# Reordering the Vector engine's steps in the attention stage and splitting the denominator reciprocal from the division

A Trainium2 kernel in raw Bass, reviewed for correctness before it was run.

## The reference

~~~python
import numpy as np
import jax
import jax.numpy as jnp
def _softmax(x, axis=-1):
    return jax.nn.softmax(x, axis=axis)
def _gelu(x):
    return jax.nn.gelu(x, approximate=True)
def _silu(x):
    return jax.nn.silu(x)
def _sigmoid(x):
    return jax.nn.sigmoid(x)
def _layernorm(x, axis=-1, eps=1e-05):
    m = jnp.mean(x, axis=axis, keepdims=True)
    v = jnp.var(x, axis=axis, keepdims=True)
    return (x - m) / jnp.sqrt(v + eps)
def _scatter_add(tgt, idx, src, axis=0):
    return tgt.at[idx].add(src)
def _segment_sum(src, seg, n):
    return jax.ops.segment_sum(src, seg, n)
kernel_name = 'mk_macaron_d1_jaxref_r8_2b5938'
def setup_inputs(seed: int=0):
    np.random.seed(seed)
    _w = jnp.asarray
    def _L0_attn_setup():
        import jax, jax.numpy as jnp
        import numpy as np
        N_HEADS = 16
        CHUNK = 128
        def _phi(x):
            return jax.nn.elu(x) + 1.0
        key = jax.random.key(seed)
        ks = jax.random.split(key, 5)
        d = 128
        scale = (2.0 / (d + d)) ** 0.5
        W = lambda k: jax.random.normal(k, (d, d), jnp.float32) * scale
        return {'x': jax.random.normal(ks[0], (4, 512, d), jnp.float32), 'Wq': W(ks[1]), 'bq': jnp.zeros((d,), jnp.float32), 'Wk': W(ks[2]), 'bk': jnp.zeros((d,), jnp.float32), 'Wv': W(ks[3]), 'bv': jnp.zeros((d,), jnp.float32), 'Wo': W(ks[4]), 'bo': jnp.zeros((d,), jnp.float32)}
    _L0_attn_in = _L0_attn_setup()
    def _L0_ffn_setup():
        import jax, jax.numpy as jnp
        import numpy as np
        EPS = float(jnp.finfo(jnp.float32).eps)
        TOP_K = 2
        def rmsnorm(x, w):
            return x * jax.lax.rsqrt(jnp.mean(x * x, axis=-1, keepdims=True) + EPS) * w
        B, T, D_IN, D_MODEL, D_FF, D_OUT, E = (8, 128, 128, 128, 512, 128, 8)
        STD = 0.02
        key = jax.random.key(seed)
        ks = jax.random.split(key, 8)
        return {'s': jax.random.normal(ks[0], (B, T, D_IN), dtype=jnp.float32), 'W_in': STD * jax.random.normal(ks[1], (D_MODEL, D_IN), dtype=jnp.float32), 'in_norm_w': jnp.ones((D_MODEL,), dtype=jnp.float32), 'Wr': STD * jax.random.normal(ks[2], (E, D_MODEL), dtype=jnp.float32), 'expert_bias': jnp.zeros((E,), dtype=jnp.float32), 'Wg': STD * jax.random.normal(ks[3], (E, D_FF, D_MODEL), dtype=jnp.float32), 'Wu': STD * jax.random.normal(ks[4], (E, D_FF, D_MODEL), dtype=jnp.float32), 'Wd': STD * jax.random.normal(ks[5], (E, D_MODEL, D_FF), dtype=jnp.float32), 'enorm_w': jnp.ones((E, D_MODEL), dtype=jnp.float32), 'out_norm_w': jnp.ones((D_MODEL,), dtype=jnp.float32), 'W_out': STD * jax.random.normal(ks[6], (D_OUT, D_MODEL), dtype=jnp.float32)}
    _L0_ffn_in = _L0_ffn_setup()
    _d = {'L0_attn_x': _L0_attn_in['x'], 'L0_attn_Wq': _L0_attn_in['Wq'], 'L0_attn_bq': _L0_attn_in['bq'], 'L0_attn_Wk': _L0_attn_in['Wk'], 'L0_attn_bk': _L0_attn_in['bk'], 'L0_attn_Wv': _L0_attn_in['Wv'], 'L0_attn_bv': _L0_attn_in['bv'], 'L0_attn_Wo': _L0_attn_in['Wo'], 'L0_attn_bo': _L0_attn_in['bo'], 'L0_ffn_W_in': _L0_ffn_in['W_in'], 'L0_ffn_in_norm_w': _L0_ffn_in['in_norm_w'], 'L0_ffn_Wr': _L0_ffn_in['Wr'], 'L0_ffn_expert_bias': _L0_ffn_in['expert_bias'], 'L0_ffn_Wg': _L0_ffn_in['Wg'], 'L0_ffn_Wu': _L0_ffn_in['Wu'], 'L0_ffn_Wd': _L0_ffn_in['Wd'], 'L0_ffn_enorm_w': _L0_ffn_in['enorm_w'], 'L0_ffn_out_norm_w': _L0_ffn_in['out_norm_w'], 'L0_ffn_W_out': _L0_ffn_in['W_out']}
    _x0 = _d['L0_attn_x']
    _d['L0_attn_x'] = jax.random.normal(jax.random.fold_in(jax.random.key(seed), 1), (8, 1024, 128), dtype=_x0.dtype)
    del _x0
    return _d
def reference(L0_attn_x, L0_attn_Wq, L0_attn_bq, L0_attn_Wk, L0_attn_bk, L0_attn_Wv, L0_attn_bv, L0_attn_Wo, L0_attn_bo, L0_ffn_W_in, L0_ffn_in_norm_w, L0_ffn_Wr, L0_ffn_expert_bias, L0_ffn_Wg, L0_ffn_Wu, L0_ffn_Wd, L0_ffn_enorm_w, L0_ffn_out_norm_w, L0_ffn_W_out):
    def _L0_attn_ref(x, Wq, bq, Wk, bk, Wv, bv, Wo, bo):
        import jax, jax.numpy as jnp
        import numpy as np
        N_HEADS = 16
        CHUNK = 128
        def _phi(x):
            return jax.nn.elu(x) + 1.0
        b, s, dm = x.shape
        h = N_HEADS
        d = dm // h
        def proj(W, bias):
            y = x @ W.T + bias
            return y.reshape(b, s, h, d).transpose(0, 2, 1, 3).reshape(b * h, s, d)
        q = _phi(proj(Wq, bq))
        k = _phi(proj(Wk, bk))
        v = proj(Wv, bv)
        C = CHUNK
        n = s // C
        to_chunks = lambda t: t.reshape(b * h, n, C, d).transpose(1, 0, 2, 3)
        qc, kc, vc = (to_chunks(q), to_chunks(k), to_chunks(v))
        mask = jnp.tril(jnp.ones((C, C), bool))
        def step(carry, inp):
            S, z = carry
            qi, ki, vi = inp
            scores = jnp.einsum('bqd,bkd->bqk', qi, ki)
            scores = jnp.where(mask, scores, jnp.zeros((), scores.dtype))
            num = jnp.einsum('bqk,bkd->bqd', scores, vi) + jnp.einsum('bqd,bde->bqe', qi, S)
            kcum = jnp.cumsum(ki, axis=1) + z[:, None, :]
            den = jnp.sum(qi * kcum, axis=-1, keepdims=True)
            out = num / den
            S2 = S + jnp.einsum('bkd,bke->bde', ki, vi)
            z2 = z + ki.sum(axis=1)
            return ((S2, z2), out)
        init = (jnp.zeros((b * h, d, d), x.dtype), jnp.zeros((b * h, d), x.dtype))
        _, outs = jax.lax.scan(step, init, (qc, kc, vc))
        out = outs.transpose(1, 0, 2, 3).reshape(b, h, s, d).transpose(0, 2, 1, 3).reshape(b, s, dm)
        return out @ Wo.T + bo
    def _L0_ffn_ref(s, W_in, in_norm_w, Wr, expert_bias, Wg, Wu, Wd, enorm_w, out_norm_w, W_out):
        import jax, jax.numpy as jnp
        import numpy as np
        EPS = float(jnp.finfo(jnp.float32).eps)
        TOP_K = 2
        def rmsnorm(x, w):
            return x * jax.lax.rsqrt(jnp.mean(x * x, axis=-1, keepdims=True) + EPS) * w
        B, T, _ = s.shape
        x = s.reshape(B * T, -1)
        h = rmsnorm(x @ W_in.T, in_norm_w)
        logits = h @ Wr.T
        _, idx = jax.lax.top_k(logits + expert_bias, TOP_K)
        sel = jnp.take_along_axis(logits, idx, axis=-1)
        g_topk = jax.nn.softmax(sel, axis=-1)
        N = logits.shape[0]
        gates = jnp.zeros_like(logits).at[jnp.arange(N)[:, None], idx].set(g_topk)
        out = jnp.zeros_like(h)
        for e in range(Wg.shape[0]):
            gate = jax.nn.silu(h @ Wg[e].T)
            up = h @ Wu[e].T
            oe = rmsnorm(gate * up @ Wd[e].T, enorm_w[e])
            out = out + gates[:, e:e + 1] * oe
        s_hat = rmsnorm(out, out_norm_w) @ W_out.T
        return s_hat.reshape(B, T, -1)
    x = L0_attn_x
    x = x + 0.5 * _L0_ffn_ref(_layernorm(x, axis=-1), L0_ffn_W_in, L0_ffn_in_norm_w, L0_ffn_Wr, L0_ffn_expert_bias, L0_ffn_Wg, L0_ffn_Wu, L0_ffn_Wd, L0_ffn_enorm_w, L0_ffn_out_norm_w, L0_ffn_W_out)
    x = x + _L0_attn_ref(_layernorm(x, axis=-1), L0_attn_Wq, L0_attn_bq, L0_attn_Wk, L0_attn_bk, L0_attn_Wv, L0_attn_bv, L0_attn_Wo, L0_attn_bo)
    x = x + 0.5 * _L0_ffn_ref(_layernorm(x, axis=-1), L0_ffn_W_in, L0_ffn_in_norm_w, L0_ffn_Wr, L0_ffn_expert_bias, L0_ffn_Wg, L0_ffn_Wu, L0_ffn_Wd, L0_ffn_enorm_w, L0_ffn_out_norm_w, L0_ffn_W_out)
    return x
_drawn_inputs = setup_inputs
def setup_inputs(seed=0):
    import zlib
    import numpy as np
    out = dict(_drawn_inputs(seed))
    spreads = {'L0_attn_bq': (0.0, 0.1),
     'L0_attn_bk': (0.0, 0.1),
     'L0_attn_bv': (0.0, 0.1),
     'L0_attn_bo': (0.0, 0.1),
     'L0_ffn_in_norm_w': (1.0, 0.2),
     'L0_ffn_expert_bias': (0.0, 0.1),
     'L0_ffn_enorm_w': (1.0, 0.2),
     'L0_ffn_out_norm_w': (1.0, 0.2)}
    factors = {}
    for name, (base, spread) in spreads.items():
        noise = np.random.default_rng([zlib.crc32(name.encode()), seed]).standard_normal(out[name].shape)
        drawn = base * np.exp(spread * noise) if base else spread * noise
        out[name] = jnp.asarray(drawn.astype(out[name].dtype))
    for name, factor in factors.items():
        out[name] = (out[name] * factor).astype(out[name].dtype)
    return out
~~~

## The kernel before

This version passed the check below.

Parts that the change does not touch are left out, as marked.

~~~python
from contextlib import ExitStack
import concourse.bass as bass
import concourse.mybir as mybir
import numpy as np
F32, F32R, BF16, I32 = mybir.dt.float32, mybir.dt.float32r, mybir.dt.bfloat16, mybir.dt.int32
ALU, ACT, AX = mybir.AluOpType, mybir.ActivationFunctionType, mybir.AxisListType
P = 128
BATCH, SEQ = 8, 1024
TILES = BATCH * SEQ // P
FIRST = 2
QUAD = 4
GROUPS = TILES // QUAD
EXPERTS, TOP, FF = 8, 2, 512
CHUNKS = FF // P
SLOT_TILES = TILES * TOP + EXPERTS
HEADS, HD = 16, 8
HV = HD + 1
PAIR_QUADS = TOP * TILES // 4
CHUNK_TILES = SEQ // P
KV = HEADS * HV * HD
LN_EPS = 1e-5
RMS_EPS = float(np.finfo(np.float32).eps)
ROW = P + 4
BACK = 4
OUT_ROWS = TOP * TILES * P
SCATTER_LAG = 7
# ... lines 27 to 32 left out
THIRDS = [(0, 6 * HV * HD), (6 * HV * HD, 11 * HV * HD), (11 * HV * HD, KV)]
def least(a, b):
    return a if not isinstance(a, int) else min(a, b)
def staggered(engine, count, unroll, steps, before=None, back=2):
    most = max(lag for lag, _ in steps)
    depth = -(-(most + back) // unroll) * unroll
# ... lines 39 to 57 left out
def build(nc, d):
    with ExitStack() as ctx:
        def sb(name, shape, dt=F32):
            return ctx.enter_context(nc.sbuf_tensor(name, shape, dt))
        def sem(name):
            return ctx.enter_context(nc.semaphore(name))
# ... lines 64 to 75 left out
        ones = sb("ones", [P, P])
        head_mask = sb("head_mask", [P, HEADS * HV])
        iota_col = sb("iota_col", [P, SLOT_TILES])
        iota_bf = sb("iota_bf", [P, SLOT_TILES], BF16)
# ... lines 80 to 129 left out
        phi = sb("phi", [P, 4, 2 * P])
        v_one = sb("v_one", [P, 4, HEADS * HV])
        kv = sb("kv", [P, 2, KV])
        bqkv, bias_rest = kv[:, 0, 0:3 * P], kv[:, 1, 0:3 * P]
        intra = sb("intra", [P, 2, HEADS * HV])
        q_t = sb("q_t", [P, 4, P])
        state = sb("state", [P, 4, HEADS * HV])
        recip_den = sb("recip_den", [P, 2, HEADS])
        att = sb("att", [P, 2, P])
        att_t = sb("att_t", [P, 2, P])
        psum = ctx.enter_context(nc.psum_tensor("psum", [P, 8, 512], F32))
        h_dram = nc.dram_tensor("h_dram", [TILES * P, P], F32, kind="Internal").ap()
        out_dram = nc.dram_tensor("out_dram", [OUT_ROWS + SLOT_TILES * P, ROW], F32, kind="Internal").ap()
# ... lines 143 to 177 left out
        SMALL_LOADS = [(w_in, "w_in"), (w_out, "w_out"), (wo, "wo"), (wr, "wr"), (wqkv, "wqkv"),
# ... lines 179 to 182 left out
        ROW_LOADS = [(enorm, "enorm"), (rbias, "rbias"), (bo, "bo")]
        N_LOADS = len(SMALL_LOADS) + len(ROW_LOADS) + 1
        @block.sync
        def _(sp):
# ... lines 187 to 196 left out
            def ffn(layer, stage):
                off = layer * GROUPS
                def store_h(i, u):
                    sp.wait_ge(h_scaled, off + i + 1)
                    sp.dma_start(h_dram[bass.ds(i * (QUAD * P), QUAD * P), :].rearrange("(k p) m -> p k m", p=P),
                                 h[:, u, :, :]).then_inc(h_stored[u], 16)
                staggered(sp, GROUPS, 2, [(0, store_h)])
                for p in range(2):
                    sp.wait_ge(h_stored[p], 8 * (off + GROUPS))
# ... lines 206 to 217 left out
                if layer == 0:
                    staggered(sp, GROUPS, BACK, [(0, load_back)], back=4)
                else:
                    staggered(sp, GROUPS, BACK, [(0, load_back), (10, store_x)])
                end_stage(sp, stage + 3)
            ffn(0, 2)
# ... lines 224 to 227 left out
        def _(pe):
            end_stage(pe, 1)
            def ffn(layer, stage):
# ... lines 231 to 250 left out
                def router(i, u):
# ... lines 252 to 256 left out
                    last.then_inc(logits_done, 1)
                staggered(pe, GROUPS, 2, [(3, turn_ln), (4, product_in), (6, turn_h), (7, router)])
                end_stage(pe, stage)
                pe.wait_ge(route_pe, layer * 2 + 1)
# ... lines 261 to 273 left out
                pe.matmul(psum[:, 2, 0:SLOT_TILES], hot_place[:, 0, :], hot_row[:, 0, :],
                          start=True, stop=False, skip_group_check=True).then_inc(route_act, 1)
                staggered(pe, PAIR_QUADS, 2, [(0, place)])
                end_stage(pe, stage + 1)
                pe.wait_ge(experts_loaded, 48)
# ... lines 279 to 301 left out
                def down(i, u):
# ... lines 303 to 308 left out
                    last.then_inc(down_done, 1)
                staggered(pe, SLOT_TILES, 4, [(0, turn_slots), (1, gate_and_up), (2, down)], before=read_experts)
                end_stage(pe, stage + 2)
                def turn_mix(i, u):
# ... lines 313 to 317 left out
                def product_out(i, u):
# ... lines 319 to 323 left out
                    last.then_inc(y_done, 1)
                staggered(pe, GROUPS, 2, [(6, product_out), (5, turn_mix)])
                end_stage(pe, stage + 3)
            def attention():
# ... lines 328 to 343 left out
                def add_state(i, u):
                    wait(pe, state_ready, i)
                    pe.wait_ge(phi_ready, i + 1)
                    pe.matmul(psum[:, 5, 0:HEADS * HV], phi[:, u % 4, P:2 * P], v_one[:, u % 4, :],
                              start=(u == 0), stop=(u == CHUNK_TILES - 1), skip_group_check=True).then_inc(state_done, 1)
                def sums(i, u):
                    pe.wait_ge(kv_ready, i + 1)
# ... lines 351 to 353 left out
                def read_state(i, u):
                    pe.wait_ge(q_t_ready, i + 1)
                    wait(pe, state_ready, i)
                    wait(pe, total_done, i)
                    pe.matmul(psum[:, 7, 0:HEADS * HV], q_t[:, u % 4, :], state[:, (u + 3) % 4, :], start=True, stop=True).then_inc(inter_done, 1)
                def turn_att(i, u):
                    pe.wait_ge(att_ready, i + 1)
# ... lines 361 to 363 left out
                def product_o(i, u):
# ... lines 365 to 367 left out
                    pe.matmul(psum[:, 0, 0:P], att_t[:, u % 2, :], wo[:, :], start=True, stop=True).then_inc(o_done, 1)
                staggered(pe, TILES, CHUNK_TILES, [(20, turn_att), (15, turn_q), (15, sums), (10, turn_ln), (11, product_qkv),
                                                   (15, add_state), (18, read_state), (21, product_o)])
                end_stage(pe, 6)
# ... lines 372 to 375 left out
        def _(act_e):
            end_stage(act_e, 1)
            def ffn(layer, stage):
# ... lines 379 to 396 left out
                def keep_h_t(i, u):
                    act_e.wait_ge(h_turned, off + i + 1)
                    wait(act_e, logits_done, off + i - 1)
                    act_e.activation(h_t[:, u, :], psum[:, 4 + u, :], ACT.Copy, scale=in_norm[:, 0:1]).then_inc(h_t_ready, 1)
                staggered(act_e, GROUPS, 2, [(4, square_h), (3, keep_ln_t), (6, keep_h_t), (0, root_variance)])
                end_stage(act_e, stage)
                act_e.wait_ge(route_exp, 2 * layer + 1)
# ... lines 404 to 412 left out
                act_e.wait_ge(route_pe, 2 * layer + 2)
                staggered(act_e, PAIR_QUADS, 2, [(0, hot_rows)])
                end_stage(act_e, stage + 1)
                n0 = layer * SLOT_TILES
# ... lines 417 to 435 left out
                def square_slots(i, u):
                    act_e.wait_ge(down_done, n0 + i + 1)
                    wait(act_e, scattered[u], 4 * (n0 + i) - 4 * u)
                    act_e.activation(slot_sq[:, u, :], psum[:, 5 + u % 2, 0:P], ACT.Square,
                                     accum_out=slot_out[:, u, P:P + 1]).then_inc(slot_sumsq, 1)
                staggered(act_e, SLOT_TILES, 4, [(0, keep_slot_ht), (0, fetch_up), (1, silu_gate), (2, square_slots)],
                          before=read_experts, back=4)
                end_stage(act_e, stage + 2)
# ... lines 444 to 457 left out
                def keep_mix_t(i, u):
                    act_e.wait_ge(mix_turned, off + i + 1)
                    wait(act_e, y_done, off + i - 1)
                    act_e.activation(h_t[:, u % 2, :], psum[:, u % 2, :], ACT.Copy, scale=out_norm[:, 0:1]).then_inc(mix_t_ready, 1)
                staggered(act_e, GROUPS, BACK, [(3, square_mix), (0, root_back), (5, keep_mix_t)])
                end_stage(act_e, stage + 3)
            def attention():
                def root_variance(i, u):
                    if u == 0:
                        act_e.wait_ge(a_stats, i + CHUNK_TILES)
                        wait(act_e, a_rstd, i)
                        act_e.activation(std[:, :, :], mean_var[:, :, :, 1], ACT.Sqrt, bias=eps_ln[:, 0:1]).then_inc(a_std, CHUNK_TILES)
                def keep_ln_t(i, u):
                    act_e.wait_ge(a_turned, i + 1)
# ... lines 472 to 474 left out
                def normalise(i, u):
                    q, k = u // QUAD, u % QUAD
                    act_e.wait_ge(a_shift, i - u + CHUNK_TILES)
                    wait(act_e, a_turned, i - 7)
                    act_e.activation(ln[:, q, k, :], x[:, bass.ds(i, 1), :].rearrange("p a m -> p (a m)"),
                                     ACT.Identity, scale=rstd[:, q, k:k + 1], bias=shift[:, q, k:k + 1]).then_inc(a_normed, 1)
                def elu_parts(i, u):
# ... lines 482 to 486 left out
                    wait(act_e, kv_ready, i - 3)
                    act_e.activation(v_one[:, u % 4, :].rearrange("p (h e) -> p h e", h=HEADS)[:, :, 0:HD],
                                     psum[:, 1, 2 * P:3 * P].rearrange("p (h d) -> p h d", h=HEADS), ACT.Copy).then_inc(a_exps, 1)
                def keep_q_t(i, u):
                    act_e.wait_ge(q_turned, i + 1)
                    wait(act_e, inter_done, i - 3)
                    act_e.activation(q_t[:, u % 4, :], psum[:, 6, 0:P], ACT.Copy).then_inc(q_t_ready, 1)
                def keep_att_t(i, u):
                    act_e.wait_ge(att_turned, i + 1)
                    wait(act_e, o_done, i - 1)
                    act_e.activation(att_t[:, u % 2, :], psum[:, 6, 0:P], ACT.Copy).then_inc(att_t_ready, 1)
                staggered(act_e, TILES, CHUNK_TILES, [(20, keep_att_t), (12, elu_parts), (15, keep_q_t), (10, keep_ln_t),
                                                      (9, normalise), (8, root_variance)])
                end_stage(act_e, 6)
# ... lines 501 to 504 left out
        def _(pool):
            pool.memset(slot_out[:, :, :], 0.0)
            end_stage(pool, 1)
            def ffn(layer, stage):
                off = layer * GROUPS
                def normalise(i, u):
# ... lines 511 to 515 left out
                    pool.tensor_tensor(ln[:, u, :, :], ln[:, u, :, :],
                                       rstd[:, u, :].unsqueeze(2).broadcast_to([P, QUAD, P]), ALU.mult).then_inc(normed, 1)
                staggered(pool, GROUPS, 2, [(1, normalise)])
                end_stage(pool, stage)
                def hot_rows(j, u):
# ... lines 521 to 524 left out
                pool.wait_ge(route_pe, 2 * layer + 2)
                staggered(pool, PAIR_QUADS, 2, [(0, hot_rows)])
                end_stage(pool, stage + 1)
                n0 = layer * SLOT_TILES
# ... lines 529 to 535 left out
                def scatter(i, u):
# ... lines 537 to 539 left out
                    pool.indirect_dma_start(out=out_dram[:, :],
                                            out_offset=bass.IndirectOffsetOnAxis(ap=scatter_now[:, u:u + 1], axis=0),
                                            in_=slot_out[:, u, :], in_offset=None).then_inc(scattered[u], 16)
                staggered(pool, SLOT_TILES, 4, [(0, gather), (SCATTER_LAG, scatter)])
                for u in range(4):
                    pool.wait_ge(scattered[u], 4 * (n0 + SLOT_TILES))
                end_stage(pool, stage + 2)
                def scale_first(i, u):
                    pool.wait_ge(back_step, 2 * (off + i) + 2)
                    wait(pool, mixed, off + i - 1)
                    pool.tensor_tensor(scaled_first[:, u % 2, :, :], back[:, u, 0, :, 0:P],
                                       back_scale[:, u % 2, 0, :].unsqueeze(2).broadcast_to([P, QUAD, P]), ALU.mult).then_inc(first_scaled, 1)
                staggered(pool, GROUPS, BACK, [(1, scale_first)])
                end_stage(pool, stage + 3)
            def attention():
                def products(i, u):
                    pool.wait_ge(phi_ready, i + 1)
                    wait(pool, sums_done, 3 * i - 3)
                    k = phi[:, u % 4, P:2 * P].rearrange("p (h d) -> p h d", h=HEADS)
                    v = v_one[:, u % 4, :].rearrange("p (h e) -> p h e", h=HEADS)
                    pool.tensor_tensor(kv[:, u % 2, :].rearrange("p (h e d) -> p h e d", h=HEADS, e=HV),
                                       k.unsqueeze(2).broadcast_to([P, HEADS, HV, HD]),
                                       v.unsqueeze(3).broadcast_to([P, HEADS, HV, HD]), ALU.mult).then_inc(kv_ready, 1)
                def add_bo(i, u):
                    pool.wait_ge(a_normed, i + 1)
                    xt = x[:, bass.ds(i, 1), :].rearrange("p a m -> p (a m)")
                    pool.tensor_tensor(xt, xt, bo[:, :], ALU.add).then_inc(bo_added, 1)
                def halve(i, u):
                    pool.wait_ge(read_done, 3 * i + 3)
                    pairs = read[:, u % 2, :].rearrange("p (n d) -> p n d", d=HD)
                    pool.tensor_tensor(pairs[:, :, 0:HD // 2], pairs[:, :, 0:HD // 2], pairs[:, :, HD // 2:HD], ALU.add).then_inc(halved, 1)
                staggered(pool, TILES, CHUNK_TILES, [(17, halve), (14, products), (14, add_bo)])
                end_stage(pool, 6)
            ffn(0, 2)
# ... lines 574 to 576 left out
        def _(dve):
# ... lines 578 to 604 left out
            def ffn(layer, stage):
                off = layer * GROUPS
                def statistics(i, u):
                    if layer == 0 and isinstance(i, int) and i in (0, FIRST):
                        dve.wait_ge(first_loaded if i == 0 else rest_loaded, 16)
# ... lines 610 to 616 left out
                    last.then_inc(stats_done, 1)
                def reciprocals(i, u):
                    dve.wait_ge(std_ready, off + i + 1)
                    wait(dve, normed, off + i - 1)
# ... lines 621 to 629 left out
                def keep_logits(i, u):
                    dve.wait_ge(logits_done, off + i + 1)
                    dve.tensor_copy(logits[:, bass.ds(i * QUAD, QUAD), :].rearrange("p k e -> p (k e)"),
                                    psum[:, 6 + u, 0:QUAD * EXPERTS]).then_inc(logits_kept, 1)
                staggered(dve, GROUPS, 2, [(5, scale_h), (1, reciprocals), (0, statistics), (8, keep_logits)])
                end_stage(dve, stage)
                def then(instruction):
# ... lines 637 to 647 left out
                    if e:
                        last = dve.tensor_tensor(beats[:, :, e, 0:e], scratch[:, :, 0:e],
                                                 scratch[:, :, e:e + 1].broadcast_to([P, TILES, e]), ALU.is_ge)
                    if e < EXPERTS - 1:
                        n = EXPERTS - 1 - e
                        last = dve.tensor_tensor(beats[:, :, e, e + 1:EXPERTS], scratch[:, :, e + 1:EXPERTS],
                                                 scratch[:, :, e:e + 1].broadcast_to([P, TILES, n]), ALU.is_gt)
                then(last)
                then(dve.tensor_reduce(slot_of[:, :, :], beats[:, :, :, :], AX.X, ALU.add))
                then(dve.tensor_scalar(picked[:, :, :], slot_of[:, :, :], float(TOP) - 0.5, None, ALU.is_lt))
                then(dve.tensor_scalar(scratch[:, :, :], picked[:, :, :], -1.0, 1e30, ALU.add, ALU.mult))
                then(dve.tensor_tensor(scratch[:, :, :], scratch[:, :, :], logits[:, :, :], ALU.add))
                then(dve.tensor_reduce(per_token[:, 0, :], scratch[:, :, :], AX.X, ALU.max))
                dve.tensor_tensor(scratch[:, :, :], scratch[:, :, :], over_experts(per_token[:, 0, :]),
                                  ALU.subtract).then_inc(route_exp, 1)
                dve.tensor_reduce(picks_here[:, :], picked[:, :, :].rearrange("p t e -> p e t"), AX.X, ALU.add).then_inc(route_pe, 1)
                dve.wait_ge(route_exp, 2 * layer + 2)
                then(dve.tensor_reduce(per_token[:, 0, :], gates[:, :, :], AX.X, ALU.add))
                then(dve.reciprocal(per_token[:, 1, :], per_token[:, 0, :]))
                then(dve.tensor_tensor(gates[:, :, :], gates[:, :, :], over_experts(per_token[:, 1, :]), ALU.mult))
                dve.wait_ge(route_act, 2 * layer + 1)
                then(dve.tensor_copy(counts[:, :], psum[:, 1, 0:EXPERTS]))
                then(dve.tensor_scalar(row_tmp[:, 0:TILES], iota_col[:, 0:TILES], float(P), None, ALU.mult))
                then(dve.tensor_tensor(over, counts[:, :].unsqueeze(2).broadcast_to([P, EXPERTS, TILES]),
                                       row_tmp[:, 0:TILES].unsqueeze(1).broadcast_to([P, EXPERTS, TILES]), ALU.is_gt))
                then(dve.tensor_reduce(tile_count[:, :], over, AX.X, ALU.add))
                then(dve.tensor_tensor_scan(tile_end[:, :], ones[:, 0:EXPERTS], tile_count[:, :], 0.0, ALU.mult, ALU.add))
                then(dve.tensor_tensor(first_slot[:, :], tile_end[:, :], tile_count[:, :], ALU.subtract))
                then(dve.scalar_tensor_tensor(out=first_slot[:, :], in0=first_slot[:, :], scalar=float(P),
                                              in1=psum[:, 0, 0:EXPERTS], op0=ALU.mult, op1=ALU.add))
                for e in range(EXPERTS):
                    last = dve.tensor_tensor_scan(slot_of[:, :, e], ones[:, 0:TILES], picked[:, :, e],
                                                  first_slot[:, e:e + 1], ALU.mult, ALU.add)
                then(last)
                then(dve.tensor_tensor(slot_of[:, :, :], slot_of[:, :, :], picked[:, :, :], ALU.subtract))
                then(dve.tensor_tensor(slot_of[:, :, :], slot_of[:, :, :], picked[:, :, :], ALU.mult))
                then(dve.tensor_reduce(pair_slot[:, 1, :], slot_of[:, :, :], AX.X, ALU.max))
                then(dve.tensor_reduce(per_token[:, 0, :], slot_of[:, :, :], AX.X, ALU.add))
                then(dve.tensor_tensor(pair_slot[:, 0, :], per_token[:, 0, :], pair_slot[:, 1, :], ALU.subtract))
                then(dve.tensor_tensor(scratch[:, :, :], slot_of[:, :, :], over_experts(pair_slot[:, 1, :]), ALU.is_equal))
                then(dve.tensor_tensor(scratch[:, :, :], scratch[:, :, :], gates[:, :, :], ALU.mult))
                then(dve.tensor_reduce(pair_gate[:, 1, :], scratch[:, :, :], AX.X, ALU.add))
                then(dve.tensor_tensor(scratch[:, :, :], gates[:, :, :], scratch[:, :, :], ALU.subtract))
                then(dve.tensor_reduce(pair_gate[:, 0, :], scratch[:, :, :], AX.X, ALU.add))
                then(dve.tensor_copy(pair_int[:, 0, :, :], pair_slot[:, :, :]))
                then(dve.tensor_scalar(pair_int[:, 1, :, :], pair_int[:, 0, :, :], P - 1, None, ALU.bitwise_and))
                then(dve.tensor_copy(pair_place[:, :, :], pair_int[:, 1, :, :]))
                then(dve.tensor_tensor(pair_tile[:, :, :], pair_slot[:, :, :], pair_place[:, :, :], ALU.subtract))
                then(dve.tensor_scalar(pair_tile[:, :, :], pair_tile[:, :, :], 1.0 / P, None, ALU.mult))
                then(dve.tensor_tensor(ended, tile_end[:, :].unsqueeze(1).broadcast_to([P, SLOT_TILES, EXPERTS]),
                                       iota_col[:, :].unsqueeze(2).broadcast_to([P, SLOT_TILES, EXPERTS]), ALU.is_le))
                then(dve.tensor_reduce(row_tmp[:, :], ended, AX.X, ALU.add))
                then(dve.tensor_scalar(row_tmp[:, :], row_tmp[:, :], float(EXPERTS - 1), float(P), ALU.min, ALU.mult))
                then(dve.tensor_copy(tile_expert[:, 3:3 + SLOT_TILES], row_tmp[:, :]))
                dve.memset(hot_place[:, 0, :], 0.0)
                dve.memset(hot_row[:, 0, :], 0.0).then_inc(route_pe, 1)
                dve.wait_ge(route_act, 2 * layer + 2)
                slots = pair_place[:, :, :].rearrange("p w t -> p (w t)")
                tiles = pair_tile[:, :, :].rearrange("p w t -> p (w t)")
                def one_hots(j, u):
                    wait(dve, hot_used, layer * PAIR_QUADS + j - 1)
                    for k in range(3):
                        last = dve.tensor_scalar(hot_tile[:, u, k, :], iota_bf[:, :], tiles[:, bass.ds(j * 4 + k, 1)], None, ALU.is_equal)
                    last.then_inc(hot_marked, 1)
                    for k in range(4):
                        last = dve.tensor_scalar(hot_place[:, 4 * u + k, :], iota_bf[:, 0:P], slots[:, bass.ds(j * 4 + k, 1)], None,
                                                 ALU.is_equal)
                    last.then_inc(hot_ready, 1)
                staggered(dve, PAIR_QUADS, 2, [(0, one_hots)])
                dve.wait_ge(hot_used, (layer + 1) * PAIR_QUADS)
                then(dve.tensor_scalar(row_of[:, :], psum[:, 2, 0:SLOT_TILES], -1.0, None, ALU.add))
                then(dve.tensor_scalar(row_tmp[:, :], row_of[:, :], 0.0, None, ALU.is_lt))
                then(dve.tensor_tensor(row_tmp[:, :], row_tmp[:, :], spare_row[:, :], ALU.mult))
                then(dve.tensor_tensor(row_tmp[:, :], row_tmp[:, :], row_of[:, :], ALU.add))
                then(dve.tensor_copy(scatter_row[:, :], row_tmp[:, :]))
                then(dve.tensor_scalar(row_tmp[:, :], row_of[:, :], float(TILES * P), -float(TILES * P), ALU.is_ge, ALU.mult))
                then(dve.tensor_tensor(row_tmp[:, :], row_tmp[:, :], row_of[:, :], ALU.add))
                then(dve.tensor_scalar(row_tmp[:, :], row_tmp[:, :], 0.0, None, ALU.max))
                then(dve.tensor_copy(gather_row[:, :], row_tmp[:, :]))
                end_stage(dve, stage + 1)
                n0 = layer * SLOT_TILES
                registers = [dve.alloc_register(f"dve_expert_{layer}_{k}") for k in range(6)]
                norm_at = {}
                def read_experts(t):
                    dve.load(registers, tile_expert[0:1, bass.ds(t + 1, 6)])
                    for k in range(6):
                        norm_at[k] = dve.snap(registers[k], min_val=0, max_val=(EXPERTS - 1) * P)
                def fetch_gate(i, u):
                    if layer == 0 and isinstance(i, int) and i == 0:
                        dve.wait_ge(experts_loaded, 48)
                    wait(dve, gate_up, n0 + i - 1)
                    dve.tensor_copy(gate_now[:, u % 2, :], wg[:, bass.ds(norm_at[u + 2] * CHUNKS, FF)]).then_inc(gate_fetched, 1)
                def times_up(i, u):
                    dve.wait_ge(silu_done, n0 + i + 1)
                    wait(dve, down_done, n0 + i - 1)
                    dve.tensor_tensor(act_t[:, u % 2, :], silu[:, u % 2, :], psum[:, 3 + u % 2, :], ALU.mult).then_inc(act_done, 1)
                def scale_slots(i, u):
                    dve.wait_ge(slot_sumsq, n0 + i + 1)
                    at = norm_at[(u + 2) % 4]
                    dve.tensor_tensor(slot_out[:, u, 0:P], psum[:, 5 + u % 2, 0:P], enorm[:, bass.ds(at, P)], ALU.mult).then_inc(slot_ready, 1)
                staggered(dve, SLOT_TILES, 4, [(0, fetch_gate), (1, times_up), (2, scale_slots)], before=read_experts)
                end_stage(dve, stage + 2)
                def scales(i, u):
                    dve.wait_ge(back_rms_ready, off + i + 1)
                    wait(dve, mixed, off + i - 1)
                    dve.reciprocal(back_scale[:, u % 2, :, :], back_rms[:, u % 2, :, :]).then_inc(back_step, 1)
                    dve.wait_ge(back_step, 2 * (off + i) + 1)
                    dve.tensor_tensor(back_scale[:, u % 2, :, :], back_scale[:, u % 2, :, :],
                                      pair_gate[:, :, bass.ds(i * QUAD, QUAD)], ALU.mult).then_inc(back_step, 1)
                def mix(i, u):
                    dve.wait_ge(first_scaled, off + i + 1)
                    wait(dve, mix_scaled, off + i - 1)
                    wait(dve, mix_sumsq, off + i - 1)
                    for k in range(QUAD):
                        last = dve.scalar_tensor_tensor(out=ln[:, u % 2, k, :], in0=back[:, u, 1, k, 0:P],
                                                        scalar=back_scale[:, u % 2, 1, k:k + 1], in1=scaled_first[:, u % 2, k, :],
                                                        op0=ALU.mult, op1=ALU.add)
                    last.then_inc(mixed, 1)
                def scale_mix(i, u):
                    dve.wait_ge(mix_rms_ready, off + i + 1)
                    dve.reciprocal(rrms[:, u % 2, :], rms[:, u % 2, :]).then_inc(mix_rrms, 1)
                    wait(dve, mix_turned, off + i - 1)
                    dve.wait_ge(mix_rrms, off + i + 1)
                    dve.tensor_tensor(h[:, u % 2, :, :], ln[:, u % 2, :, :],
                                      rrms[:, u % 2, :].unsqueeze(2).broadcast_to([P, QUAD, P]), ALU.mult).then_inc(mix_scaled, 1)
                def add_x(i, u):
                    dve.wait_ge(y_done, off + i + 1)
                    xs = x[:, bass.ds(i * QUAD, QUAD), :].rearrange("p k m -> p (k m)")
                    dve.scalar_tensor_tensor(out=xs, in0=psum[:, 2 + u % 2, :], scalar=0.5, in1=xs, op0=ALU.mult,
                                             op1=ALU.add).then_inc(x_added, 1)
                staggered(dve, GROUPS, BACK, [(7, add_x), (4, scale_mix), (2, mix), (1, scales)])
                end_stage(dve, stage + 3)
            def attention():
                def statistics(i, u):
                    wait(dve, a_stats, i - 7)
                    dve.bn_stats(stats[:, u // QUAD, u % QUAD, :], x[:, bass.ds(i, 1), :].rearrange("p a m -> p (a m)")).then_inc(a_bn, 1)
                def aggregate(i, u):
                    wait_apart(dve, a_bn, i + 1, passed)
                    if u == 0 and not (isinstance(i, int) and i == 0):
                        wait_apart(dve, a_shift, i, passed)
                    dve.bn_aggr(mean_var[:, u // QUAD, u % QUAD, :], stats[:, u // QUAD, u % QUAD, :]).then_inc(a_stats, 1)
                def reciprocals(i, u):
                    if u == 0:
                        dve.wait_ge(a_std, i + CHUNK_TILES)
                        wait(dve, a_normed, i)
                        dve.reciprocal(rstd[:, :, :], std[:, :, :]).then_inc(a_rstd, CHUNK_TILES)
                        dve.wait_ge(a_rstd, i + CHUNK_TILES)
                        dve.scalar_tensor_tensor(out=shift[:, :, :], in0=mean_var[:, :, :, 0], scalar=-1.0, in1=rstd[:, :, :],
                                                 op0=ALU.mult, op1=ALU.mult).then_inc(a_shift, CHUNK_TILES)
                def make_phi(i, u):
                    dve.wait_ge(a_exps, i + 1)
                    wait(dve, state_done, i - 3)
                    wait(dve, kv_ready, i - 3)
                    dve.scalar_tensor_tensor(out=phi[:, u % 4, :], in0=exps[:, u % 2, :], scalar=1.0, in1=relus[:, u % 2, :],
                                             op0=ALU.min, op1=ALU.add).then_inc(phi_ready, 1)
                def keep_state(i, u):
                    dve.wait_ge(state_done, i + 1)
                    wait(dve, inter_done, i - 2)
                    if u == CHUNK_TILES - 1:
                        dve.memset(state[:, u % 4, :], 0.0).then_inc(state_ready, 1)
                        return
                    dve.tensor_tensor(state[:, u % 4, :], psum[:, 5, 0:HEADS * HV], head_mask[:, :], ALU.mult).then_inc(state_ready, 1)
                def read_sums(i, u):
                    q = phi[:, u % 4, 0:P].rearrange("p (h d) -> p h d", h=HEADS)
                    wait(dve, reduced, i - 1)
                    for n, (a, b) in enumerate(THIRDS):
                        h0, h1 = a // (HV * HD), b // (HV * HD)
                        dve.wait_ge(sums_done, 3 * i + n + 1)
                        dve.tensor_tensor(read[:, u % 2, a:b].rearrange("p (h e d) -> p h e d", e=HV, d=HD),
                                          psum[:, 2 + n, 0:b - a].rearrange("p (h e d) -> p h e d", e=HV, d=HD),
                                          q[:, h0:h1, :].unsqueeze(2).broadcast_to([P, h1 - h0, HV, HD]), ALU.mult).then_inc(read_done, 1)
                def reduce_sums(i, u):
                    dve.wait_ge(halved, i + 1)
                    wait(dve, att_ready, i - 1)
                    dve.tensor_reduce(intra[:, u % 2, :], read[:, u % 2, :].rearrange("p (n d) -> p n d", d=HD)[:, :, 0:HD // 2],
                                      AX.X, ALU.add).then_inc(reduced, 1)
                def add_inter(i, u):
                    dve.wait_ge(reduced, i + 1)
                    dve.wait_ge(inter_done, i + 1)
                    dve.tensor_tensor(intra[:, u % 2, :], intra[:, u % 2, :], psum[:, 7, 0:HEADS * HV], ALU.add).then_inc(total_done, 1)
                def divide(i, u):
                    dve.wait_ge(total_done, i + 1)
                    both = intra[:, u % 2, :].rearrange("p (h e) -> p h e", h=HEADS)
                    dve.reciprocal(recip_den[:, u % 2, :], both[:, :, HD]).then_inc(den_done, 1)
                    dve.wait_ge(den_done, i + 1)
                    wait(dve, att_turned, i - 1)
                    dve.tensor_tensor(att[:, u % 2, :].rearrange("p (h d) -> p h d", h=HEADS), both[:, :, 0:HD],
                                      recip_den[:, u % 2, :].unsqueeze(2).broadcast_to([P, HEADS, HD]), ALU.mult).then_inc(att_ready, 1)
                def add_x(i, u):
                    dve.wait_ge(o_done, i + 1)
                    dve.wait_ge(bo_added, i + 1)
                    xt = x[:, bass.ds(i, 1), :].rearrange("p a m -> p (a m)")
                    dve.tensor_tensor(xt, psum[:, 0, 0:P], xt, ALU.add).then_inc(att_added, 1)
                staggered(dve, TILES, CHUNK_TILES, [(18, reduce_sums), (9, reciprocals), (16, read_sums), (19, add_inter), (16, keep_state),
                                                    (13, make_phi), (22, add_x), (19, divide), (1, aggregate), (0, statistics)])
                end_stage(dve, 6)
            ffn(0, 2)
            attention()
            ffn(1, 7)
def kernel(L0_attn_x, L0_attn_Wq, L0_attn_bq, L0_attn_Wk, L0_attn_bk, L0_attn_Wv, L0_attn_bv, L0_attn_Wo, L0_attn_bo,
           L0_ffn_W_in, L0_ffn_in_norm_w, L0_ffn_Wr, L0_ffn_expert_bias, L0_ffn_Wg, L0_ffn_Wu, L0_ffn_Wd,
           L0_ffn_enorm_w, L0_ffn_out_norm_w, L0_ffn_W_out):
    import concourse.bacc as bacc
    from concourse.bass_utils import run_bass_kernel_spmd
    def laid(a):
        return np.ascontiguousarray(a)
    part, col = np.arange(P)[:, None], np.arange(P)[None, :]
    tiles = np.arange(SLOT_TILES)[None, :]
    head = np.arange(HEADS * HV)[None, :] // HV
    arrays = {
        "x": laid(np.reshape(L0_attn_x, (BATCH * SEQ, P))),
        "w_in": laid(np.transpose(L0_ffn_W_in)), "w_out": laid(np.transpose(L0_ffn_W_out)),
        "wo": laid(np.transpose(L0_attn_Wo)), "wr": laid(np.transpose(L0_ffn_Wr)),
        "wqkv": laid(np.concatenate([np.transpose(L0_attn_Wq), np.transpose(L0_attn_Wk), np.transpose(L0_attn_Wv)], 1)),
        "wg": laid(np.transpose(L0_ffn_Wg, (2, 0, 1)).reshape(P, EXPERTS * FF)),
        "wu": laid(np.transpose(L0_ffn_Wu, (2, 0, 1)).reshape(P, EXPERTS * FF)),
        "wd": laid(np.transpose(np.reshape(L0_ffn_Wd, (EXPERTS, P, CHUNKS, P)), (3, 0, 2, 1)).reshape(P, EXPERTS * FF)),
        "in_norm": laid(np.reshape(L0_ffn_in_norm_w, (P, 1))), "out_norm": laid(np.reshape(L0_ffn_out_norm_w, (P, 1))),
        "enorm": laid(np.reshape(L0_ffn_enorm_w, (EXPERTS * P,))), "rbias": laid(L0_ffn_expert_bias),
        "bqkv": laid(np.concatenate([L0_attn_bq, L0_attn_bk, L0_attn_bv])), "bo": laid(L0_attn_bo),
        "ident": laid((part == col).astype(np.float32)),
        "upto_here": laid((part <= col).astype(np.float32)),
        "before_here": laid((part < col).astype(np.float32)),
        "head_mask": laid((part // HD == head).astype(np.float32)),
        "iota_col": laid(np.broadcast_to(tiles, (P, SLOT_TILES)).astype(np.float32)),
        "pair_row": laid((1 + P * np.arange(TOP * TILES)[None, :] + part).astype(np.float32)),
        "spare_row": laid((OUT_ROWS + 1 + P * tiles + part).astype(np.float32)),
    }
    nc = bacc.Bacc("TRN2", target_bir_lowering=False, num_devices=1)
    d = {n: nc.dram_tensor("in_" + n, a.shape, F32, kind="ExternalInput").ap() for n, a in arrays.items()}
    d["out"] = nc.dram_tensor("out_x", (BATCH * SEQ, P), F32, kind="ExternalOutput").ap()
    build(nc, d)
    r = run_bass_kernel_spmd(nc, [{"in_" + n: a for n, a in arrays.items()}], core_ids=[0])
    return r.results[0]["out_x"].reshape(BATCH, SEQ, P)
~~~

## The change

The attention stage runs as a software pipeline in which each compute engine executes a list of lagged steps per trip. The change splits `divide` into `invert`, which takes the reciprocal of the denominators, and a shorter `divide`, and puts other Vector work between them so that the wait on `den_done` is already met when it is reached. It also spreads the small statistics steps and the per-chunk `reciprocals` among the longer steps. Lags, buffers and semaphore counts stay the same.

~~~diff
--- before.py
+++ after.py
@@ -824,12 +824,14 @@
                 def add_inter(i, u):
                     dve.wait_ge(reduced, i + 1)
                     dve.wait_ge(inter_done, i + 1)
                     dve.tensor_tensor(intra[:, u % 2, :], intra[:, u % 2, :], psum[:, 7, 0:HEADS * HV], ALU.add).then_inc(total_done, 1)
-                def divide(i, u):
+                def invert(i, u):
                     dve.wait_ge(total_done, i + 1)
                     both = intra[:, u % 2, :].rearrange("p (h e) -> p h e", h=HEADS)
                     dve.reciprocal(recip_den[:, u % 2, :], both[:, :, HD]).then_inc(den_done, 1)
+                def divide(i, u):
+                    both = intra[:, u % 2, :].rearrange("p (h e) -> p h e", h=HEADS)
                     dve.wait_ge(den_done, i + 1)
                     wait(dve, att_turned, i - 1)
                     dve.tensor_tensor(att[:, u % 2, :].rearrange("p (h d) -> p h d", h=HEADS), both[:, :, 0:HD],
                                       recip_den[:, u % 2, :].unsqueeze(2).broadcast_to([P, HEADS, HD]), ALU.mult).then_inc(att_ready, 1)
@@ -837,10 +839,11 @@
                     dve.wait_ge(o_done, i + 1)
                     dve.wait_ge(bo_added, i + 1)
                     xt = x[:, bass.ds(i, 1), :].rearrange("p a m -> p (a m)")
                     dve.tensor_tensor(xt, psum[:, 0, 0:P], xt, ALU.add).then_inc(att_added, 1)
-                staggered(dve, TILES, CHUNK_TILES, [(18, reduce_sums), (9, reciprocals), (16, read_sums), (19, add_inter), (16, keep_state),
-                                                    (13, make_phi), (22, add_x), (19, divide), (1, aggregate), (0, statistics)])
+                staggered(dve, TILES, CHUNK_TILES, [(18, reduce_sums), (1, aggregate), (0, statistics), (16, read_sums), (19, add_inter),
+                                                    (16, keep_state), (19, invert), (13, make_phi), (22, add_x), (19, divide),
+                                                    (9, reciprocals)])
                 end_stage(dve, 6)
             ffn(0, 2)
             attention()
             ffn(1, 7)
~~~

## The check

The check is the build for the chip, then a run in the instruction-level simulator with its race detector on. The run must end, and the outputs must be finite and agree with the reference within bounds. The ways it can end:

A. it passes
B. a data race: two accesses to the same memory (SBUF, PSUM or DRAM) that nothing orders, a PSUM bank conflict among them
C. a semaphore race: a wait that different increments can meet, or an increment or clear that is not ordered with a wait and can change what the wait sees
D. deadlock or hang: instructions wait on each other for ever, whether the build finds the cycle, the simulator stops, or the run times out
E. NaN or inf turns up in an output or on the way
F. wrong values: finite, but they differ from the reference by more than the check allows
G. a read of memory that was never written or still holds another tile's data, or an access out of bounds
H. the build refuses the kernel: no space, an operand or instruction that the hardware rules do not allow, or a check of the builder such as low-precision accumulation
I. the chip stops the program with an error

## The review, before the run

In trip t, `staggered` calls each step on tile t − lag, in list order, with u = tile mod 8. The Vector queue is in order, so a wait blocks every later entry. Lags are unchanged, so the risk lies in pairs of steps whose order within one trip has flipped.

**Split of `divide`.** The order is now `add_inter`(19), `keep_state`(16), `invert`(19), `make_phi`(13), `add_x`(22), `divide`(19).
- `invert` waits `total_done` ≥ i+1, which `add_inter` raised earlier in the same trip.
- `divide` waits `den_done` ≥ i+1, which `invert` raised. The reciprocal also follows the sum, so `intra` is complete.
- `recip_den` and `intra` have two slots. `reduce_sums(i)` waits `att_ready` ≥ i−1, so `divide(i-2)` is finished before tile i reuses either slot. Safe.

**Other engines.**
- `divide` is at lag 19 and `turn_att` on the Tensor engine at 20.
- `add_x` at 22 follows `product_o` at 21.
- `make_phi` at 13 follows `elu_parts` at 12.
- Scalar `normalise` at lag 9 needs `a_shift` from the same trip. No Vector step ahead of `reciprocals` in that trip needs that `normalise`.

No cross-engine cycle appears.

**Bank accesses.** The PSUM operands and their waits (`sums_done`, `inter_done`, `state_done`, `o_done`) are unchanged, and so are shapes and dtypes.

**Statistics.** `aggregate(t-1)` still precedes `statistics(t)`. Its wait on `a_bn` ≥ i+1 concerns a tile from the previous trip. `stats` has eight slots, guarded by `wait(dve, a_stats, i - 7)`. Safe.

**`mean_var`, `aggregate` and `reciprocals`.** This place deserves the least trust. `mean_var` holds one chunk of eight tiles. `aggregate` writes a slot per tile. `root_variance` on the Scalar engine reads all the variances. `reciprocals` at u == 0 reads all the means to form `shift`. The slots are protected from the next chunk by `wait_apart(dve, a_shift, i, passed)` in `aggregate` at u == 0.

The numbers for the first chunk are:
- `reciprocals(0)` has lag 9, so it runs in trip 9. It ends with `.then_inc(a_shift, CHUNK_TILES)`, taking `a_shift` from 0 to 8.
- `aggregate(8)` has lag 1, so it also runs in trip 9. Its u is 0 and its tile is not 0, so it waits `a_shift` ≥ 8.

Before the change, `(9, reciprocals)` was second in the list and `(1, aggregate)` ninth, so the increment came first. Now `aggregate` is second and `reciprocals` last. In trip 9 the Vector engine waits at `aggregate(8)` for an increment that only its own later `reciprocals(0)` can issue. Nothing else shown raises `a_shift`.

The other inputs of `reciprocals(0)` are ready. Tiles 0 to 7 were aggregated by trip 8, so `a_stats` is 8 and `root_variance(0)` can raise `a_std` to 8. Only the position in the queue blocks it.

The other engines then stop. `normalise(0)` on the Scalar engine waits `a_shift` ≥ 8, `turn_ln` on the Tensor engine needs `a_normed`, and GpSimd's `add_bo` needs it too. The same pairing would recur at trips 17, 25 and so on, but the first one already stops the run. The first feed-forward stage finishes normally before it.

**Remaining doubt.** The bodies of `wait_apart` and `staggered` are not shown. If `passed` let the wait be skipped, `bn_aggr` would overwrite the tile 0 mean before `shift` reads it. That would be a race or wrong values, not a pass. Sorting inside `staggered` is implausible, since the written lists are not in lag order. Moving `reciprocals` ahead of `aggregate` would restore the order while keeping the `invert` split.

Chances: A 3%, B 2%, C 1%, D 91%, E 0.5%, F 1%, G 0.5%, H 0.5%, I 0.5%.

Forecast: D

## The result

The version deadlocked.

~~~text
DeadlockException: Deadlock detected!
simulate(): machine quiescent with 23 timeline(s) still parked — deadlock:
  core 0 I-10742: parked on DeviceAcquire { device: Engine { engine: Activation, component: WAIT_STAGE }, role: OTHER, parts: DeviceParts { mask: 65535, mode: 0 } }
  core 0 I-1280: parked on DeviceAcquire { device: Engine { engine: PE, component: WAIT_STAGE }, role: OTHER, parts: DeviceParts { mask: 65535, mode: 0 } }
  core 0 I-1280: parked on SemWait { wait: SyncWait { sync_type: semaphore, id: 176, ant_name: Some("a_normed"), wait_mode: sem_ge_imm, wait_value: Some(1), wait_reg: None }, receive_overhead_ns: 29 }
  core 0 I-1282: parked on DeviceAcquire { device: Engine { engine: PE, component: WAIT_STAGE }, role: OTHER, parts: DeviceParts { mask: 65535, mode: 0 } }
  core 0 I-227: parked on SemWait { wait: SyncWait { sync_type: semaphore, id: 104, ant_name: Some("stage_done"), wait_mode: sem_ge_imm, wait_value: Some(30), wait_reg: None }, receive_overhead_ns: 0 }
  core 0 I-4116: parked on SemWait { wait: SyncWait { sync_type: semaphore, id: 180, ant_name: Some("a_shift"), wait_mode: sem_ge_imm, wait_value: Some(8), wait_reg: None }, receive_overhead_ns: 8 }
  core 0 I-4118: parked on DeviceAcquire { device: Engine { engine: Activation, component: WAIT_STAGE }, role: OTHER, parts: DeviceParts { mask: 65535, mode: 0 } }
  core 0 I-4120: parked on DeviceAcquire { device: Engine { engine: Activation, component: WAIT_STAGE }, role: OTHER, parts: DeviceParts { mask: 65535, mode: 0 } }
  core 0 I-4122: parked on DeviceAcquire { device: Engine { engine: Activation, component: WAIT_STAGE }, role: OTHER, parts: DeviceParts { mask: 65535, mode: 0 } }
  core 0 I-4124: parked on DeviceAcquire { device: Engine { engine: Activation, component: WAIT_STAGE }, role: OTHER, parts: DeviceParts { mask: 65535, mode: 0 } }
  core 0 I-4126: parked on DeviceAcquire { device: Engine { engine: Activation, component: WAIT_STAGE }, role: OTHER, parts: DeviceParts { mask: 65535, mode: 0 } }
  core 0 I-4127: parked on DeviceAcquire { device: Engine { engine: Activation, component: WAIT_STAGE }, role: OTHER, parts: DeviceParts { mask: 65535, mode: 0 } }
  core 0 I-4128: parked on DeviceAcquire { device: Engine { engine: Activation, component: WAIT_STAGE }, role: OTHER, parts: DeviceParts { mask: 65535, mode: 0 } }
  core 0 I-4135: parked on DeviceAcquire { device: Engine { engine: Activation, component: ISSUE_QUEUE }, role: OTHER, parts: DeviceParts { mask: 65535, mode: 0 } }
  c
~~~

## The repair

A later version passed the same check. Against the failing version:

~~~diff
--- before.py
+++ after.py
@@ -834,21 +834,21 @@
                     dve.wait_ge(den_done, i + 1)
                     wait(dve, att_turned, i - 1)
                     dve.tensor_tensor(att[:, u % 2, :].rearrange("p (h d) -> p h d", h=HEADS), both[:, :, 0:HD],
                                       recip_den[:, u % 2, :].unsqueeze(2).broadcast_to([P, HEADS, HD]), ALU.mult).then_inc(att_ready, 1)
                 def add_x(i, u):
                     dve.wait_ge(o_done, i + 1)
                     dve.wait_ge(bo_added, i + 1)
                     xt = x[:, bass.ds(i, 1), :].rearrange("p a m -> p (a m)")
                     dve.tensor_tensor(xt, psum[:, 0, 0:P], xt, ALU.add).then_inc(att_added, 1)
-                staggered(dve, TILES, CHUNK_TILES, [(18, reduce_sums), (1, aggregate), (0, statistics), (16, read_sums), (19, add_inter),
+                staggered(dve, TILES, CHUNK_TILES, [(18, reduce_sums), (0, statistics), (16, read_sums), (19, add_inter),
                                                     (16, keep_state), (19, invert), (13, make_phi), (22, add_x), (19, divide),
-                                                    (9, reciprocals)])
+                                                    (9, reciprocals), (1, aggregate)])
                 end_stage(dve, 6)
             ffn(0, 2)
             attention()
             ffn(1, 7)
 def kernel(L0_attn_x, L0_attn_Wq, L0_attn_bq, L0_attn_Wk, L0_attn_bk, L0_attn_Wv, L0_attn_bv, L0_attn_Wo, L0_attn_bo,
            L0_ffn_W_in, L0_ffn_in_norm_w, L0_ffn_Wr, L0_ffn_expert_bias, L0_ffn_Wg, L0_ffn_Wu, L0_ffn_Wd,
            L0_ffn_enorm_w, L0_ffn_out_norm_w, L0_ffn_W_out):
     import concourse.bacc as bacc
     from concourse.bass_utils import run_bass_kernel_spmd
~~~

## Why

The fault is the position of two entries in the Vector engine's list:

`[(18, reduce_sums), (1, aggregate), (0, statistics), ...`
`(9, reciprocals)])`

In trip t each step runs on tile t − lag, in list order. The body of `staggered` is left out above, but the result and the repair agree with this reading.

At u == 0, on any tile but 0, `aggregate` calls `wait_apart(dve, a_shift, i, passed)`. It does so because its `bn_aggr` starts to overwrite the previous chunk's `mean_var`. In the code shown, only `reciprocals` raises `a_shift`, with `.then_inc(a_shift, CHUNK_TILES)`.

Tile 8 has lag 1 in `aggregate`, so `aggregate(8)` runs in trip 9. Tile 0 has lag 9 in `reciprocals`, so `reciprocals(0)` also runs in trip 9. In code order on the Vector queue, the waiter `aggregate(8)` comes from the second entry of the list and the holder `reciprocals(0)` from the last. `aggregate(8)` needs `a_shift` ≥ 8, the value is 0, and the increment of 8 lies behind the wait on the same in-order queue. The Vector engine waits for its own later instruction.

Before the change, `(9, reciprocals)` was second and `(1, aggregate)` ninth, so the increment came first.

The message fits this account:
- One entry is parked on `a_shift` with `wait_value: Some(8)`. The text does not name its engine. Both `normalise` for tiles 0 to 7 (`i - u + CHUNK_TILES` is 8) and `aggregate(8)` wait for that value. The neighbouring entries queued on the Activation wait stage suggest `normalise`. Either way, the first `reciprocals` never completed.
- One entry is parked on `a_normed` ≥ 1, next to entries for the PE wait stage. `a_normed` is raised by `normalise`, so it falls silent in turn.
- The wait on `stage_done` ≥ 30 is consistent with an engine waiting for stage 6 to end, if five engines each add one per stage. The body of `end_stage` is left out.

The other input of `reciprocals(0)` is not what holds it. `aggregate(7)` runs in trip 8, so `a_stats` reaches 8 and `root_variance(0)` can raise `a_std` to 8.

The repair takes `(1, aggregate)` out of second place and puts it after `(9, reciprocals)`. In trip 9 `reciprocals(0)` now raises `a_shift` to 8, and `aggregate(8)` then finds its wait met. Trip 17 works the same way with 16. This is a cure: the wait stays and still protects `mean_var`, and the increment now comes before it.

The move also puts `statistics(t)` ahead of `aggregate(t-1)`, which is harmless. `statistics(t)` waits for `a_stats` ≥ t − 7, and the trips before t have already brought it to t − 1. `aggregate(t-1)` needs `a_bn` from an earlier trip.

The split of `divide` into `invert` and `divide` has nothing to do with the fault. It is present in the version that passed. The late place of `reciprocals` is also not wrong in itself, since it stays late in the repair.

Deleting the `a_shift` wait would not be a cure (not run). With the failing order, `aggregate(8)` would replace the mean of tile 0 before `shift` is formed from it.

The evidence leaves two things open. The parked list is cut off, so the Vector engine's own entry cannot be identified. The bodies of `wait_apart`, `staggered` and `end_stage` are left out.

## On a chip

Yes, the chip would hang too: the code puts the wait ahead of the only increment that can meet it, on one engine. The Trainium skill's "PSUM — Partial Sum Buffer" states that the Vector engine's queue is strict FIFO, and its "Debugging Trainium Hangs" lists an unsatisfiable semaphore wait among the causes of a hang, which ends in an execute timeout. No chip run is shown.

## The review in hindsight

The review was right in both cause and letter. The deciding step was to work out the trip in which each of the two steps reaches the chunk boundary: `reciprocals(0)` at lag 9 and `aggregate(8)` at lag 1 both fall in trip 9. It then compared their places in the old and new lists and found that "the Vector engine waits at `aggregate(8)` for an increment that only its own later `reciprocals(0)` can issue".

It also checked that the `a_std` input was already available, so that queue position alone was the block. It predicted the Scalar engine's wait on `a_shift` ≥ 8 and the Tensor engine's need for `a_normed`, and both semaphores appear in the message, next to entries for those engines' wait stages.

It named the unseen bodies of `wait_apart` and `staggered` as the remaining doubt and said what a skipped wait would mean. The remedy it proposed, `reciprocals` ahead of `aggregate` with the `invert` split kept, is the order that the repair uses. No real flaw stands out.

## What to carry to other kernels

When steps of a software pipeline are reordered on one in-order engine, list every wait whose semaphore the same engine raises, and compute the trip (tile plus lag) of the waiter and of the incrementer. If both fall in the same trip, the incrementer must stand earlier in the list. Unchanged lags and semaphore counts do not show that this holds. Pay most attention to waits that fire only at a chunk boundary, since here all earlier trips run cleanly and the first boundary stops the kernel.
